# A change to a kernel

A Trainium2 kernel in raw Bass for eight cores. Each change is traced through the code before it is run; then its result is given, and at the end why.

## The inputs

From the reference program:

~~~python
kernel_name = 'mk_macaron_d1_jaxref_1024_1448ea'
def setup_inputs(seed: int = 0):
    np.random.seed(seed)
    _w = jnp.asarray
    def _L0_attn_setup():
        import jax, jax.numpy as jnp
        import numpy as np
        DIM = 1024
        DIM_HEAD = 128
        HEADS = 8
        DIM_INNER = DIM_HEAD * HEADS
        key = jax.random.key(seed)
        k_x, k_qkv, k_out = jax.random.split(key, 3)
        x = jax.random.normal(k_x, (2, 2048, DIM), dtype=jnp.float32)
        gamma = jnp.ones((DIM,), dtype=jnp.float32)
        w_qkv = jax.random.uniform(k_qkv, (DIM_INNER * 3, DIM), dtype=jnp.float32, minval=-1.0, maxval=1.0) / np.sqrt(DIM)
        w_out = jax.random.uniform(k_out, (DIM, DIM_INNER), dtype=jnp.float32, minval=-1.0, maxval=1.0) / np.sqrt(DIM_INNER)
        return {'x': x, 'gamma': gamma, 'w_qkv': w_qkv, 'w_out': w_out}
    _L0_attn_in = _L0_attn_setup()
    def _L0_ffn_setup():
        import jax, jax.numpy as jnp
        import numpy as np
        LORA_DIM = 16
        LORA_TOKEN_INDEX = 1
        B, S, D, H = (4, 2048, 1024, 4096)
        key = jax.random.key(seed)
        ks = jax.random.split(key, 6)
        x = jax.random.normal(ks[0], (B, S, D), dtype=jnp.float32)
        W1 = jax.random.normal(ks[1], (H, D), dtype=jnp.float32) * 0.02
        b1 = jnp.zeros((H,), dtype=jnp.float32)
        W2 = jax.random.normal(ks[2], (D, H), dtype=jnp.float32) * 0.02
        b2 = jnp.zeros((D,), dtype=jnp.float32)
        scale = jnp.asarray(0.001, dtype=jnp.float32)
        return {'x': x, 'W1': W1, 'b1': b1, 'W2': W2, 'b2': b2, 'scale': scale}
    _L0_ffn_in = _L0_ffn_setup()
    _d = {
        "L0_attn_x": _L0_attn_in["x"],
        "L0_attn_gamma": _L0_attn_in["gamma"],
        "L0_attn_w_qkv": _L0_attn_in["w_qkv"],
        "L0_attn_w_out": _L0_attn_in["w_out"],
        "L0_ffn_W1": _L0_ffn_in["W1"],
        "L0_ffn_b1": _L0_ffn_in["b1"],
        "L0_ffn_W2": _L0_ffn_in["W2"],
        "L0_ffn_b2": _L0_ffn_in["b2"],
        "L0_ffn_scale": _L0_ffn_in["scale"],
    }
    _x0 = _d["L0_attn_x"]
    _d["L0_attn_x"] = jax.random.normal(jax.random.fold_in(jax.random.key(seed), 1), (16, 2048, 1024), dtype=_x0.dtype)
    del _x0
    return _d
~~~

## The kernel

This version passes the check below. Parts that the changes do not touch are left out, as marked.

~~~python
import contextlib
import numpy as np
import ml_dtypes
import concourse.bass as bass
import concourse.mybir as mybir
F32 = mybir.dt.float32
BF16 = mybir.dt.bfloat16
AF = mybir.ActivationFunctionType
ALU = mybir.AluOpType
AX = mybir.AxisListType
bfnp = ml_dtypes.bfloat16
DM = 1024
S = 2048
BPC = 2
H = 4096
CC = 8
HC = 32
DH = 128
HEADS = 8
NHALF = 2
HPH = 4
SCALE_ATTN = DH ** -0.5
CUSH = 30.0
NT = 1024
LN_EPS = 1e-5
QO0, K0, V0 = 0, 5 * S, 8 * S
NSLAB = 24
SLABW = 4096
SM_B1, SM_GAM, SM_B2, SM_SCALE, SM_W = 0, HC, HC + CC, HC + 2 * CC, HC + 2 * CC + 1
def host_constants():
    c = {}
    c["ident_bf"] = np.eye(128, dtype=bfnp)
    j = np.arange(128)[None, :]
    k = np.arange(128)[:, None]
    c["tri_bf"] = np.where(j >= k, 1.0, 0.0).astype(bfnp)
    mask = np.zeros((128, 4), np.float32)
    for i in range(4):
        mask[32 * i, i] = 1.0
    c["mask_f32"] = mask
    return c
class Sig:
    def __init__(self, sem, step, known):
        self.sem, self.step, self.known = sem, step, known
        self.seen, self.n = {}, 0
    def up(self, key):
        self.n += self.step
        self.seen[key] = self.n
        return self.step
    def at(self, key):
        return self.known[key] if self.known is not None else 1
COMPUTE_SIGS = (
    "sum_mm", "sq_mm", "tr_mm", "even_mm", "h_mm", "w2_mm", "proj_mm", "nrm_mm", "s_mm", "rs_mm", "pv_mm", "op_mm",
    "sq", "musq", "lnv", "rstd", "lt_ev", "odd", "gelu", "w2_ev", "proj_ev", "proj_evd", "nsq", "bnd_mm", "nmask", "nln", "nsqrt", "exp", "b2h",
    "add", "var", "sub", "xnd", "res", "nmax", "nprod", "nneg", "recip", "hi", "lo", "comb", "take", "oaev", "mask", "tsub", "tok", "lq_ev", "addp", "ope", "resp", "resa", "wbt",
    "cst", "warm", "mcopy", "subp", "xnp", "sqa", "shi", "slo",
)
DMA_SIGS = ("ini", "late", "xp0", "xp1", "xp2", "xp3", "xr0", "xr1", "xr2", "xr3", "evw", "evq", "ev0", "ev1", "xs2", "fl0", "fl1", "wc0", "wc1", "wc2", "last") + tuple(
    f"xl{i}" for i in range(8)) + tuple(f"st{i}" for i in range(8))
def fresh(st, seq, ti):
    return ti == 0 and not (st == "f1" and seq > 0)
def quads(st, seq, ti):
    if fresh(st, seq, ti):
        return [(0, 0), (1, 0), (0, 1), (1, 1)] + [(q, nh) for q in range(2, 8) for nh in range(2)]
    return [(q, nh) for q in range(8) for nh in range(2)]
def chunk_steps(st, seq, ti, q, nh):
    if fresh(st, seq, ti) and q == 0 and (st == "f1" or nh == 1):
        return [(0, 1), (1, 2), (2, 3), (3, 4), (4, 5), (5, 6), (6, 8)]
    if fresh(st, seq, ti) and q == 1 and nh == 0:
        return [(0, 4), (4, 8)]
    return [(0, 8)]
def cold(st, seq, n0):
    return st == "f1" and seq == 0 and n0 < NT
def applied_by_pool(st, seq, n0, cc):
    return cold(st, seq, n0) and 4 <= cc < 7
def next_norms(st, seq, ti):
    if ti == 0:
        return (st, seq, NT), (st, seq, NT + 512)
    if st == "f1":
        return ("at", seq, 0), ("at", seq, 512)
    if seq + 1 < BPC:
        return ("f1", seq + 1, 0), ("f1", seq + 1, 512)
    return None
def weight_uses():
    out = []
    for seq in range(BPC):
        for st in ("f1", "at", "f2"):
            if st == "at":
                for hh, n in [(hh, n) for hh in range(NHALF) for n in (2, 0, 1)] + [(0, 3), (1, 3)]:
                    out.append((("at", seq, hh, n), 16 + hh * 4 + n))
                continue
            for ti in range(2):
                for q in range(8):
                    out.append((("w1", st, seq, ti, q), q))
                for oc in range(8):
                    out.append((("w2", st, seq, ti, oc), 8 + oc))
    return out
USES = weight_uses()
USE_NO = {name: n for n, (name, _) in enumerate(USES)}
FEED = [n for n, (name, _) in enumerate(USES) if name[0] != "at"]
AHEAD = 3
UNITS = [(h, qb) for h in range(HEADS) for qb in range(4)]
def even_on_pe(n):
    kind, st, seq, ti, j = USES[n][0]
    return kind == "w1" and fresh(st, seq, ti) and j < 2
def even_bank(n):
    kind, st, seq, ti, j = USES[n][0]
    return ((5, 4) if st == "f1" else (4, 6))[j]
FIRST = [("v", 0, t) for t in range(8)]
FIRST += [(kind, h, nb) for kind in "qk" for h in range(2) for nb in range(2)]
FIRST += [("q", 0, 2), ("k", 0, 2), ("q", 1, 2), ("k", 1, 2)] + [("v", 0, t) for t in range(8, 12)]
FIRST += [("q", 0, 3), ("k", 0, 3)] + [("v", 0, t) for t in range(12, 16)]
LATER = [("q", 1, 3), ("k", 1, 3)]
LATER += [(kind, h, nb) for kind, h in (("q", 2), ("k", 2), ("q", 3), ("k", 3), ("q", 4), ("k", 4)) for nb in range(4)]
LATER += [("v", 1, t) for t in range(16)]
PART0 = [("p0", qb, oc) for qb in (2, 3) for oc in range(CC)]
for _h in range(5, HEADS):
    LATER += [(kind, _h, nb) for kind in "qk" for nb in range(4)]
    LATER += [PART0.pop(0) for _ in range((4, 4, 2)[_h - 5])]
LATER += PART0
HALVES = [(6, 6, 6, 6)] + [(6, 4, 5, 5)] * 5 + [(6, 5, 5, 2), (3, 3, 8, 8)]
TAIL = [(qb, oc) for oc in range(CC) for qb in (1, 2)] + [(3, oc) for oc in range(CC)]
def tail_on_pool(qb, oc):
    return qb == 2 or (qb == 3 and oc % 2 == 1)
def gathered(qb):
    return qb >= 2
class Order:
    def __init__(self):
        self.items, self.now, self.due, self.open, self.norm_at = [], 0.0, [], False, 0.0
    def settle(self):
        later, held = [], False
        for t, item in sorted(self.due, key=lambda d: d[0]):
            if t <= self.now and not (self.open and item[0] in ("norm", "bound")) and not (held and item[0] == "sq"):
                self.items.append(item)
            else:
                held = held or item[0] == "norm"
                later.append((t, item))
        self.due = later
    def hurry(self, ui):
        self.items += [item for t, item in sorted(self.due, key=lambda d: d[0])
                       if item[0] in ("comb", "tail") and item[3] == ui]
        self.due = [d for d in self.due if not (d[1][0] in ("comb", "tail") and d[1][3] == ui)]
    def add(self, item, time):
        self.items.append(item)
        self.now += time
        self.settle()
    def after(self, time, item):
        self.due.append((self.now + time, item))
# ... lines 148 to 170 left out
        for half in range(2):
# ... lines 172 to 209 left out
SCHED = attn_order()
S_BANK = (0, 1, 2)
SUM_OF = {i[4]: (i[5], i[3] // 4) for i in SCHED if i[0] == "pv"}
LAST_G = {i[5]: i[4] for i in SCHED if i[0] == "pv"}
LAST_OF = {}
# ... lines 215 to 217 left out
LAST_PROJ = [i[1:4] for i in SCHED if i[0] == "proj"][-1]
def emit(tables):
    nc = bass.Bass("TRN2", target_bir_lowering=False)
    C = host_constants()
    xT = nc.dram_tensor("xT", [BPC, CC, 128, S], F32, kind="ExternalInput").ap()
    outT = nc.dram_tensor("outT", [BPC, CC, 128, S], F32, kind="ExternalOutput").ap()
    wall = nc.dram_tensor("wall", [NSLAB, 128, SLABW], F32, kind="ExternalInput").ap()
    smallh = nc.dram_tensor("smallh", [128, SM_W], F32, kind="ExternalInput").ap()
    evd = nc.dram_tensor("evd", [2, 2, 16, DM], BF16, kind="Internal").ap()
    consts = {k: nc.inline_tensor(v, name=k).ap() for k, v in C.items()}
    with contextlib.ExitStack() as ctx:
        def sb(name, shape, dtype):
            return ctx.enter_context(nc.sbuf_tensor(name, shape, dtype))
        R = sb("R", [128, CC * S], F32)
        arena = sb("arena", [128, HC * NT], BF16)
        xn = sb("xn", [128, CC * S], BF16)
# ... lines 234 to 260 left out
        F = [xn[:, 8192 + 4096 * i: 12288 + 4096 * i].bitcast(F32) for i in range(2)]
# ... lines 262 to 265 left out
        ps = [ctx.enter_context(nc.psum_tensor(f"ps{i}", [128, 512], F32)) for i in range(8)]
# ... lines 267 to 269 left out
        for name in COMPUTE_SIGS:
            g[name] = Sig(ctx.enter_context(nc.semaphore(name=name)), 1, tables.get(name))
        for name in DMA_SIGS:
            g[name] = Sig(ctx.enter_context(nc.semaphore(name=name)), 16, tables.get(name))
        def rsl(cc, t0, w=512):
            return R[:, cc * S + t0: cc * S + t0 + w]
        def xsl(st, cc, n0, w=512):
            slot = (n0 // 512) if st == "at" else (n0 // 512) % 2
            c0 = slot * 4096 + cc * 512 + n0 % 512
            return xn[:, c0:c0 + w]
        def h_act(hc, nh):
            return arena[:, hc * NT + nh * 512: hc * NT + (nh + 1) * 512]
# ... lines 282 to 298 left out
        def evicted(e, seq, kind, h, nb):
            name = evicter(kind, h)
            e.wait_ge(g[name].sem, g[name].at((seq, kind, h, nb)))
        def evicter(kind, h):
            return "proj_evd" if h >= (1 if kind == "v" else 2) else "proj_ev"
        def qcol(h, nb):
            return (QO0 + h * S if h < 5 else V0 + (h - 5) * S) + nb * 512
        def kcol(h, t0):
            return K0 + (h % 3) * S + t0
        def vcol(hh, kt):
            return V0 + hh * 4 * S + kt * 512
        def ln_places(st, n0):
            if (st, n0) == ("f2", 0):
                return rstd, tA, ps[7], 6, 7
            if (st, n0) == ("f2", 512):
                return tC, tC, tC, 7, 5
            if n0 % NT == 0:
                return tB, tA, rstd, 6, 7
            return tC, tC, tC, 5, 4 if (st, n0) == ("at", 1536) else 7
        def four_squares(st, seq, n0):
            return n0 < NT and st != "at" and fresh(st, seq, 0)
        def sq_place(st, seq, n0, cc):
            if four_squares(st, seq, n0):
                return xn[:, 4096 + (cc % 4) * 512: 4608 + (cc % 4) * 512]
            return sqt[:, (cc % 2) * 512:(cc % 2 + 1) * 512]
        def pooled(st, seq, n0):
            return not (n0 < NT and st != "at" and fresh(st, seq, 0))
        def split_mean(st, seq, n0):
            return pooled(st, seq, n0) and not (st == "at" and n0 >= NT)
        def square_sum(st, n0):
            return evt[3] if (st, n0) == ("at", 1536) else evt[2]
        def pool_sum(st, seq, n0):
            return (st == "f2" and n0 < NT) or (cold(st, seq, n0) and n0 > 0)
        def even_place(n):
            return ps[even_bank(n)] if even_on_pe(n) else ev[n % 2]
        def lt_place(st, seq):
            return xn[0:16, 6144:7168] if fresh(st, seq, 0) else sqt[0:16, :]
        def odd_at(st, seq):
            return oddc[(2 * seq + (st == "f2")) % 2]
# ... lines 338 to 351 left out
        def attn_slab(e, name):
            n = USE_NO[name]
            e.wait_ge(g[f"wc{n % 3}"].sem, g[f"wc{n % 3}"].at(n))
            return wb[n % 3]
        def tensor_program(pe):
            freed = {}
            def bank_free(b):
                if b in freed:
                    name, key = freed[b]
                    pe.wait_ge(g[name].sem, g[name].at(key))
            def ln_mean(st, seq, n0):
                k = (st, seq, n0)
                src, _, _, b, _ = ln_places(st, n0)
                bank_free(b)
                if pool_sum(st, seq, n0):
                    pe.wait_ge(g["addp"].sem, g["addp"].at((k, 6)))
                elif split_mean(st, seq, n0):
                    pe.wait_ge(g["shi"].sem, g["shi"].at(k))
                    pe.wait_ge(g["slo"].sem, g["slo"].at(k))
                    pe.matmul(ps[b][:, :], meanb[:, :], shi, start=True, stop=False)
                    pe.matmul(ps[b][:, :], meanb[:, :], slo, start=False, stop=True).then_inc(
                        g["sum_mm"].sem, g["sum_mm"].up(k))
                    freed[b] = ("sub", (k, CC - 1))
                    return
                else:
                    pe.wait_ge(g["add"].sem, g["add"].at((k, 6)))
                pe.matmul(ps[b][:, :], meanf[:, :], src[:, :], start=True, stop=True).then_inc(
                    g["sum_mm"].sem, g["sum_mm"].up(k))
                freed[b] = ("sub", (k, CC - 1))
            def ln_square(st, seq, n0, cc):
                k = (st, seq, n0)
                b = ln_places(st, n0)[4]
                if cc == 0:
                    bank_free(b)
                pe.wait_ge(g["sq"].sem, g["sq"].at((k, cc)))
                pe.matmul(ps[b][:, :], meanb[:, :], sq_place(st, seq, n0, cc), start=(cc == 0), stop=(cc == CC - 1)).then_inc(g["sq_mm"].sem, g["sq_mm"].up((k, cc)))
                freed[b] = ("xnd", (st, seq, n0, CC - 1)) if (st, n0) == ("f2", 0) else ("var", k)
            def ln_four(st, seq, n0, half):
                k = (st, seq, n0)
                b = ln_places(st, n0)[4]
                if half == 0:
                    bank_free(b)
                pe.wait_ge(g["sqa"].sem, g["sqa"].at((k, 4 * half + 3)))
                pe.matmul(ps[b][:, :], meanb[:, :], sqt[:, 512:1024], start=(half == 0), stop=(half == 1)).then_inc(
                    g["sq_mm"].sem, g["sq_mm"].up((k, 4 * half + 3)))
                freed[b] = ("var", k)
            def turn_tokens(st, seq):
                pe.wait_ge(g["tok"].sem, g["tok"].at((st, seq)))
                bank_free(token_bank[st])
                for cc in range(CC):
                    i = pe.transpose(token_rows[st][:, cc * 128:(cc + 1) * 128], tk[:, cc * 16:(cc + 1) * 16], ident[:, :])
                i.then_inc(g["tr_mm"].sem, g["tr_mm"].up((st, seq)))
                freed[token_bank[st]] = ("lq_ev", (st, seq))
            def even_row(n):
                _, st, seq, ti, j = USES[n][0]
                pe.wait_ge(g["lt_ev"].sem, g["lt_ev"].at((st, seq)))
                bank_free(even_bank(n))
                pe.matmul(ps[even_bank(n)][:, :], ident[0:16, 0:1].broadcast_to([16, 128]),
                          lt_place(st, seq)[:, j * 512:(j + 1) * 512], start=True, stop=True).then_inc(g["even_mm"].sem, g["even_mm"].up(n))
                freed[even_bank(n)] = ("wbt", (n, 1))
            def w2_side(st, seq, ti, n, t):
                norms = next_norms(st, seq, ti)
                if norms is None:
                    return
                a, b = norms
                for k, n1 in ((a, 2), (b, 7)):
                    if n == n1 and t == 1:
                        ln_four(*k, 0)
                    if n == n1 + 1 and t == 3:
                        ln_four(*k, 1)
                if st == "f1" and ti == 1:
                    for n0, half in {(11, 1): ((1024, 0),), (13, 0): ((1536, 0),), (15, 2): ((1024, 1),)}.get((n, t), ()):
                        ln_four("at", seq, n0, half)
                    if n == 15 and t == 1:
                        ln_mean("at", seq, 1024)
                if n == 3 and t == 1:
                    ln_mean(*a)
                if n == 5 and t == 1:
                    ln_mean(*b)
                if n == 11 and t == 1 and a[0] == "f1" and a[2] == 0:
                    turn_tokens("f1", a[1])
            def ffn(st, seq):
                f = (st, seq)
                for ti in range(2):
                    t0 = ti * NT
                    base = USE_NO[("w1", st, seq, ti, 0)]
                    for n, (q, nh) in enumerate(quads(st, seq, ti)):
                        use = base + q
                        wt = wb[use % 3]
                        n0 = t0 + nh * 512
                        steps = chunk_steps(st, seq, ti, q, nh)
                        if len(steps) == 1:
                            pe.wait_ge(g["xnd"].sem, g["xnd"].at((st, seq, n0, CC - 1)))
                        for c0, c1 in steps:
                            for i in range(4):
                                if c0 == 0:
                                    bank_free(i)
                                for cc in range(c0, c1):
                                    if i == 0 and cc % 4 == 0:
                                        pe.wait_ge(g["wbt"].sem, g["wbt"].at((use, cc // 4)))
                                    if i == 0 and len(steps) > 1:
                                        done = g["xnp" if applied_by_pool(st, seq, n0, cc) else "xnd"]
                                        pe.wait_ge(done.sem, done.at((st, seq, n0, cc)))
                                    m = pe.matmul(ps[i][:, :], wt[:, cc * 512 + i * 128: cc * 512 + (i + 1) * 128],
                                                  xsl(st, cc, n0), start=(cc == 0), stop=(cc == CC - 1))
                                if c1 == CC:
                                    m.then_inc(g["h_mm"].sem, g["h_mm"].up((f, ti, q, nh, i)))
                                    freed[i] = ("gelu", (f, ti, q, nh, i))
                            if cold(st, seq, n0) and n == 0:
                                for cc in {1: (4, 5), 2: (6, 7)}.get(c0, ()):
                                    ln_square(st, seq, 512, cc)
                                if c0 == 4:
                                    ln_mean(st, seq, 512)
                    for n in range(16):
                        oc, nh = n // 2, n % 2
                        use = USE_NO[("w2", st, seq, ti, oc)]
                        wt = wb[use % 3]
                        b = n % 4
                        bank_free(b)
                        pe.wait_ge(g["gelu"].sem, g["gelu"].at((f, ti, 7, nh, 3)))
                        for k in range(HC):
                            if k % 16 == 0:
                                pe.wait_ge(g["wbt"].sem, g["wbt"].at((use, k // 16)))
                            m = pe.matmul(ps[b][:, :], wt[:, k * 128:(k + 1) * 128], h_act(k // 4 + 8 * (k % 4), nh),
                                          start=(k == 0), stop=(k == HC - 1))
                            if k % 8 == 7:
                                if k == HC - 1:
                                    m.then_inc(g["w2_mm"].sem, g["w2_mm"].up((f, ti, oc, nh)))
                                w2_side(st, seq, ti, n, k // 8)
                        freed[b] = ("w2_ev", (f, ti, oc, nh))
            def warm(count):
                for _ in range(count):
                    pe.matmul(ps[0][:, :], meanb[:, :], shi, start=True, stop=True)
            def start():
                for cc in range(CC):
                    ln_square("f1", 0, 0, cc)
                ln_mean("f1", 0, 0)
                warm(16)
                pe.wait_ge(g["ini"].sem, g["ini"].at("all"))
                turn_tokens("f1", 0)
                warm(3)
                even_row(0)
                even_row(1)
                for cc in range(4):
                    ln_square("f1", 0, 512, cc)
                warm(6)
            def attn(seq):
                wo = {}
                def out_projection(qb, oc, b, f0, f1, first, last):
                    if oc == 0:
                        pe.wait_ge(g["oaev"].sem, g["oaev"].at((seq, (12 if f1 == HPH else 28) + qb)))
                    for f8 in range(f0, f1):
                        hh, fc = f8 // HPH, f8 % HPH
                        if hh not in wo:
                            wo[hh] = attn_slab(pe, ("at", seq, hh, 3))
                        o0 = qcol(f8, qb)
                        m = pe.matmul(ps[b][:, :], wo[hh][:, fc * 1024 + oc * 128: fc * 1024 + (oc + 1) * 128],
                                      arena[:, o0:o0 + 512], start=(first and f8 == f0), stop=(last and f8 == f1 - 1))
                    if last and f1 == HPH:
                        m.then_inc(g["op_mm"].sem, g["op_mm"].up((seq, "p0", qb, oc)))
                        freed[b] = ("resa", (seq, "p0", qb, oc))
                    elif last:
                        m.then_inc(g["op_mm"].sem, g["op_mm"].up((seq, qb, oc)))
                        freed[b] = ("ope" if tail_on_pool(qb, oc) else "resa", (seq, qb, oc))
                pe.wait_ge(g["late"].sem, g["late"].at("all"))
                turn, scoring, groups = 0, False, 0
                for item in SCHED:
                    what = item[0]
                    if what in ("proj", "op", "p0", "norm", "bound"):
                        rot = (6, 7) if scoring else (0, 1, 2)
                        b = rot[turn % len(rot)]
                    if what == "proj":
                        _, kind, h, nb, half = item
                        if half == 0:
                            if groups == 3:
                                ln_four("at", seq, 1536, 1)
                                ln_mean("at", seq, 1536)
                            groups += 1
                            bank_free(b)
                            wt = attn_slab(pe, ("at", seq, h // (1 if kind == "v" else 4), "qkv".index(kind)))
                            pe.wait_ge(g["xnd"].sem,
                                       g["xnd"].at(("at", seq, (nb // 4 if kind == "v" else nb) * 512, CC - 1)))
                        for cc in range(4 * half, 4 * half + 4):
                            if kind == "v":
                                m = pe.matmul(ps[b][:, :], xsl("at", cc, nb * 128, 128),
                                              wt[:, cc * 512:(cc + 1) * 512], start=(cc == 0), stop=(cc == CC - 1))
                            else:
                                c0 = cc * 512 + (h % 4) * 128
                                m = pe.matmul(ps[b][:, :], wt[:, c0:c0 + 128], xsl("at", cc, nb * 512),
                                              start=(cc == 0), stop=(cc == CC - 1))
                        if half == 1:
                            m.then_inc(g["proj_mm"].sem, g["proj_mm"].up((seq, kind, h, nb)))
                            freed[b] = (evicter(kind, h), (seq, kind, h, nb))
                            turn += 1
                    elif what == "op":
                        _, _, qb, oc, half = item
                        if half == 0:
                            bank_free(b)
                        out_projection(qb, oc, b, 4 * half, 4 * half + 4, half == 0, half == 1)
                        turn += half
                    elif what == "p0":
                        _, _, qb, oc, _ = item
                        bank_free(b)
                        out_projection(qb, oc, b, 0, HPH, True, True)
                        turn += 1
                    elif what == "norm":
# ... lines 558 to 643 left out
            pe.wait_ge(g["cst"].sem, g["cst"].at("all"))
            warm(14)
            for seq in range(BPC):
                if seq == 0:
# ... lines 648 to 651 left out
        def scalar_program(act):
            held = {}
            def free(name):
                for s, k in held.get(name, ()):
                    act.wait_ge(g[s].sem, g[s].at(k))
            def ln_square(st, seq, n0, cc):
                k = (st, seq, n0)
                r_ready(act, st, seq, n0, cc)
                slot = f"xq{cc % 4}" if four_squares(st, seq, n0) else f"sqt{cc % 2}"
                free(slot)
                act.activation(sq_place(st, seq, n0, cc), rsl(cc, n0), AF.Square).then_inc(g["sq"].sem, g["sq"].up((k, cc)))
                if not pooled(st, seq, n0) or cc % 4 == 3:
                    held[slot] = [("sq_mm", (k, cc))]
                else:
                    held[slot] = [("sqa", (k, max(cc, cc // 4 * 4 + 1)))]
            def ln_musq(st, seq, n0):
                k = (st, seq, n0)
                _, mus, _, b, _ = ln_places(st, n0)
                if mus is tA:
                    free("tA")
                act.wait_ge(g["sum_mm"].sem, g["sum_mm"].at(k))
                act.activation(mus[:, :], ps[b][:, :], AF.Square).then_inc(g["musq"].sem, g["musq"].up(k))
# ... lines 674 to 685 left out
            def ln_squares(st, seq, n0, cc0=0, cc1=CC):
                for cc in range(cc0, cc1):
                    ln_square(st, seq, n0, cc)
# ... lines 689 to 714 left out
            def front(st, seq):
                act.wait_ge(g["cst"].sem, g["cst"].at("warm"))
                act.activation(nrx[:, 0:1], nrx[:, 1:2], AF.Ln).then_inc(g["warm"].sem, g["warm"].up(0))
                ln_squares(st, seq, 0, 0, 4)
                ini = g["ini"]
# ... lines 720 to 735 left out
            def mean_copy(st, seq, n0):
                act.copy(evt[n0 // 512][:, :], ps[ln_places(st, n0)[3]][:, :]).then_inc(
                    g["mcopy"].sem, g["mcopy"].up((st, seq, n0)))
# ... lines 739 to 874 left out
        def vector_program(dve):
            held = {}
            def free(name):
                for s, k in held.get(name, ()):
                    dve.wait_ge(g[s].sem, g[s].at(k))
            def ln_add(st, seq, n0, j):
                k = (st, seq, n0)
                t = ln_places(st, n0)[0]
                if j == 0 and st != "at":
                    r_ready(dve, st, seq, n0, 0)
                if j == 0 or st == "at" or cold(st, seq, n0):
                    r_ready(dve, st, seq, n0, j + 1)
                if j == 0:
# ... lines 888 to 897 left out
            def ln_sum(st, seq, n0):
                for j in range(7):
                    ln_add(st, seq, n0, j)
            def ln_var(st, seq, n0):
                k = (st, seq, n0)
                dve.wait_ge(g["musq"].sem, g["musq"].at(k))
                dve.wait_ge(g["sq_mm"].sem, g["sq_mm"].at((k, CC - 1)))
                _, mus, _, _, b = ln_places(st, n0)
                dve.tensor_sub(mus[:, :], ps[b][:, :], mus[:, :]).then_inc(g["var"].sem, g["var"].up(k))
            def ln_one(st, seq, n0, cc):
                k = (st, seq, n0)
                _, _, dev, b, _ = ln_places(st, n0)
                if cc == 0:
                    dve.wait_ge(g["rstd"].sem, g["rstd"].at(k))
                    free("tB")
                    free("xn")
                t = tB if cc % 2 == 0 else tA
                mine = [c for c in range(cc) if c % 2 == cc % 2 and not applied_by_pool(st, seq, n0, c)]
                if mine:
                    dve.wait_ge(g["xnd"].sem, g["xnd"].at((st, seq, n0, mine[-1])))
                dve.tensor_sub(t[:, :], rsl(cc, n0), ps[b][:, :]).then_inc(g["sub"].sem, g["sub"].up((k, cc)))
                dve.wait_ge(g["sub"].sem, g["sub"].at((k, cc)))
                if st == "at":
                    i = dve.scalar_tensor_tensor(xsl(st, cc, n0), t[:, :], gamc[:, cc:cc + 1], dev[:, :], ALU.mult,
                                                 ALU.mult)
                else:
                    i = dve.tensor_mul(xsl(st, cc, n0), t[:, :], dev[:, :])
                i.then_inc(g["xnd"].sem, g["xnd"].up((st, seq, n0, cc)))
                held["tB"] = [("xnd", (st, seq, n0, CC - 1))]
                if dev is tC:
                    held["tC"] = [("xnd", (st, seq, n0, CC - 1))]
            def first_tokens(st, seq):
# ... lines 930 to 940 left out
                held["tk"] = [("tok", (st, seq)), ("tr_mm", (st, seq)), ("odd", (st, seq))]
            def ln_apply(st, seq, n0, c0=0):
                for cc in range(c0, CC):
                    if not applied_by_pool(st, seq, n0, cc):
                        ln_one(st, seq, n0, cc)
            def make(n, half):
                kind, st, seq, ti, j = USES[n][0]
                if half == 0:
                    if even_on_pe(n):
                        dve.wait_ge(g["even_mm"].sem, g["even_mm"].at(n))
                    else:
                        dve.wait_ge(g[f"ev{n % 2}"].sem, g[f"ev{n % 2}"].at(n))
                    dve.wait_ge(g["odd"].sem, g["odd"].at((st, seq)))
                    if n >= 3:
                        name, key = released(n - 3)
                        dve.wait_ge(g[name].sem, g[name].at(key))
                dve.wait_ge(g[f"fl{half}"].sem, g[f"fl{half}"].at(n))
                odd = odd_at(st, seq)
                i0 = j // 2 + (4 if kind == "w2" else 0)
                for k in range(4):
                    cc = half * 4 + k
                    i = dve.scalar_tensor_tensor(wb[n % 3][:, cc * 512:(cc + 1) * 512], even_place(n)[:, :],
                                                 odd[:, i0 * 8 + cc: i0 * 8 + cc + 1],
                                                 F[half][:, k * 512:(k + 1) * 512], ALU.mult, ALU.add)
                i.then_inc(g["wbt"].sem, g["wbt"].up((n, half)))
            def make_slab(n):
                make(n, 0)
                make(n, 1)
            def w2_side(st, seq, ti, n):
                norms = next_norms(st, seq, ti)
                if norms is not None:
                    a, b = norms
                    for j in range(4 * n, 4 * n + 4):
                        if j < 7:
                            ln_add(*a, j)
                        elif j < 14:
                            ln_add(*b, j - 7)
                    if n == 4:
                        ln_var(*a)
                    if n == 8:
                        ln_var(*b)
                    if n == 5 and a[0] == "f1" and a[2] == 0:
                        first_tokens("f1", a[1])
                    for c in (2 * (n - 5), 2 * (n - 5) + 1):
                        if 0 <= c < CC:
                            ln_one(*a, c)
                        if CC <= c < 2 * CC:
                            ln_one(*b, c - CC)
                if st == "f1" and ti == 1:
                    for j in {13: range(6), 14: (6,)}.get(n, ()):
                        ln_add("at", seq, 1024, j)
                    for j in {14: range(6), 15: (6,)}.get(n, ()):
                        ln_add("at", seq, 1536, j)
                    if n == 14:
                        ln_var("at", seq, 1024)
                ahead = USE_NO[("w2", st, seq, ti, 0)] + n // 2 + 2
                if ahead < len(USES) and USES[ahead][0][0] != "at":
                    make(ahead, n % 2)
            def ffn(st, seq):
                f = (st, seq)
                for ti in range(2):
                    t0 = ti * NT
                    base = USE_NO[("w1", st, seq, ti, 0)]
                    if fresh(st, seq, ti):
                        dve.wait_ge(g["evw"].sem, g["evw"].at((st, seq)))
                        if not cold(st, seq, 512):
                            ln_var(st, seq, 512)
                            make_slab(base + 1)
                        else:
                            make(base + 1, 0)
                            ln_one(st, seq, 512, 0)
                            make(base + 1, 1)
                        ln_apply(st, seq, 512, 1 if cold(st, seq, 512) else 0)
                        make_slab(base + 2)
                    for m in range(3 if fresh(st, seq, ti) else 2, 10):
                        make_slab(base + m)
                    held["xn"] = [("h_mm", (f, ti, 7, 1, 3))]
                    for n in range(16):
                        oc, nh = n // 2, n % 2
                        n0 = t0 + nh * 512
                        dve.wait_ge(g["w2_ev"].sem, g["w2_ev"].at((f, ti, oc, nh)))
                        dve.tensor_add(rsl(oc, n0), rsl(oc, n0), evt[n % 2][:, :]).then_inc(
                            g["res"].sem, g["res"].up((seq, st, oc, n0)))
                        w2_side(st, seq, ti, n)
            def start():
                ln_sum("f1", 0, 0)
                ln_var("f1", 0, 0)
                first_tokens("f1", 0)
                ln_one("f1", 0, 0, 0)
                ln_one("f1", 0, 0, 1)
                make(0, 0)
                ln_one("f1", 0, 0, 2)
                ln_one("f1", 0, 0, 3)
                make(0, 1)
                ln_one("f1", 0, 0, 7)
                ln_var("f1", 0, 512)
            def attn(seq):
                def residual(key, qb, oc, b):
                    dve.wait_ge(g["op_mm"].sem, g["op_mm"].at(key))
                    if key == (seq, 3, oc):
                        dve.wait_ge(g["resa"].sem, g["resa"].at((seq, "p0", 3, oc)))
                    dve.tensor_add(rsl(oc, qb * 512), rsl(oc, qb * 512), ps[b][:, :]).then_inc(
                        g["resa"].sem, g["resa"].up(key))
                for cc in range(CC):
                    ln_one("at", seq, 1024, cc)
                    if cc == 2:
                        ln_var("at", seq, 1536)
                ln_apply("at", seq, 1536)
                held["nsq"] = [("xnd", ("at", seq, 1536, CC - 1))]
                dve.wait_ge(g["late"].sem, g["late"].at("all"))
                turn, scoring = 0, False
                for item in SCHED:
                    what = item[0]
                    if what == "s" and not scoring:
                        scoring, turn = True, 0
                    if what in ("op", "p0", "norm", "bound"):
                        rot = (6, 7) if scoring else (0, 1, 2)
                        b = rot[turn % len(rot)]
                    if what == "proj" and item[4] == 1:
                        _, kind, h, nb, half = item
                        b = ((6, 7) if scoring else (0, 1, 2))[turn % (2 if scoring else 3)]
                        turn += 1
                        if evicter(kind, h) == "proj_evd":
                            dve.wait_ge(g["proj_mm"].sem, g["proj_mm"].at((seq, kind, h, nb)))
                            if kind == "q" and h >= 5 and nb == 0:
                                dve.wait_ge(g["pv_mm"].sem, g["pv_mm"].at((seq, LAST_G[15])))
                            if kind == "k" and h >= 3 and nb == 0:
                                dve.wait_ge(g["pv_mm"].sem, g["pv_mm"].at((seq, LAST_G[4 * (h - 3) + 3])))
                            if kind == "q":
                                i = dve.tensor_scalar_mul(arena[:, qcol(h, nb):qcol(h, nb) + 512], ps[b][:, :],
                                                          float(SCALE_ATTN))
                            else:
                                c0 = kcol(h, nb * 512) if kind == "k" else vcol(h, nb)
                                i = dve.tensor_copy(arena[:, c0:c0 + 512], ps[b][:, :])
                            i.then_inc(g["proj_evd"].sem, g["proj_evd"].up((seq, kind, h, nb)))
                    elif what == "op" and item[4] == 1:
                        turn += 1
                        residual((seq, item[2], item[3]), item[2], item[3], b)
                    elif what == "p0":
                        turn += 1
                        residual((seq, "p0", item[2], item[3]), item[2], item[3], b)
                    elif what == "sq":
                        _, kind, h, nb = item
                        evicted(dve, seq, kind, h, nb)
                        if nb == 0:
                            free("nsq")
                            held["nsq"] = [("nrm_mm", (seq, kind, h))]
                        c0 = qcol(h, nb) if kind == "q" else kcol(h, nb * 512)
                        dve.tensor_mul(nsq[nb], arena[:, c0:c0 + 512], arena[:, c0:c0 + 512]).then_inc(
                            g["nsq"].sem, g["nsq"].up((seq, kind, h, nb)))
                    elif what == "norm":
                        _, kind, h = item
                        w = "qk".index(kind)
                        turn += 1
                        dve.wait_ge(g["nrm_mm"].sem, g["nrm_mm"].at((seq, kind, h)))
                        dve.reduce_max(nrm[:, w:w + 1], ps[b][:, :], AX.X).then_inc(
# ... lines 1097 to 1136 left out
                for n, (qb, oc) in enumerate(TAIL):
# ... lines 1138 to 1140 left out
                    if (qb, oc) == (1, 1):
                        ln_var("f2", seq, 0)
                    if (qb, oc) == (1, 2):
                        first_tokens("f2", seq)
                    for cc in {(1, 3): (0, 1), (1, 4): (2, 3)}.get((qb, oc), ()):
                        ln_one("f2", seq, 0, cc)
                    if (qb, oc) == (1, 5):
                        make(slab, 0)
                    for cc in {(1, 5): (4,), (1, 6): (5, 6), (1, 7): (7,)}.get((qb, oc), ()):
                        ln_one("f2", seq, 0, cc)
                    if (qb, oc) == (3, 2):
                        make(slab, 1)
# ... lines 1153 to 1158 left out
        def gpsimd_program(pool):
            held = {}
            def attn_load(n):
                sig, key = released(n - 3)
                pool.wait_ge(g[sig].sem, g[sig].at(key))
                ld = g[f"wc{n % 3}"]
                pool.dma_start(wb[n % 3][:, :], wall[USES[n][1]], max_dma_last_dim=4096).then_inc(ld.sem, ld.up(n))
            def ln_add(st, seq, n0, j):
                k = (st, seq, n0)
                t = ln_places(st, n0)[0]
                if cold(st, seq, n0) and j == 0:
                    r_ready(pool, st, seq, n0, 0)
                r_ready(pool, st, seq, n0, j + 1)
# ... lines 1172 to 1178 left out
                i.then_inc(g["addp"].sem, g["addp"].up((k, j)))
            def ln_apply(st, seq, n0):
                dev = ln_places(st, n0)[2]
                pool.wait_ge(g["mcopy"].sem, g["mcopy"].at((st, seq, n0)))
                pool.wait_ge(g["rstd"].sem, g["rstd"].at((st, seq, n0)))
                if n0 > 0:
                    pool.wait_ge(g["even_mm"].sem, g["even_mm"].at(1))
                    pool.wait_ge(g["evw"].sem, g["evw"].at((st, seq)))
                for cc in range(CC):
                    if applied_by_pool(st, seq, n0, cc):
                        t = evt[2]
                        if held.get("t"):
                            pool.wait_ge(g["xnp"].sem, g["xnp"].at(held["t"]))
                        pool.tensor_sub(t[:, :], rsl(cc, n0), evt[n0 // 512][:, :]).then_inc(
                            g["subp"].sem, g["subp"].up((st, seq, n0, cc)))
                        pool.wait_ge(g["subp"].sem, g["subp"].at((st, seq, n0, cc)))
                        pool.tensor_mul(xsl(st, cc, n0), t[:, :], dev[:, :]).then_inc(
                            g["xnp"].sem, g["xnp"].up((st, seq, n0, cc)))
                        held["t"] = (st, seq, n0, cc)
            def start():
                cst = g["cst"]
                pool.memset(nrx[:, 0:4], 1.0).then_inc(cst.sem, cst.up("warm"))
                pool.memset(shi, 1.0)
                pool.memset(meanb[:, :], 1.0 / DM)
# ... lines 1203 to 1207 left out
                for j in range(7):
                    ln_add("f1", 0, 512, j)
                ln_apply("f1", 0, 0)
                ln_apply("f1", 0, 512)
            def add_squares(k, c0, c1):
                s = square_sum(k[0], k[2])
                for cc in range(c0, c1):
                    if cc % 4 == 0:
                        continue
# ... lines 1217 to 1257 left out
            def attn(seq):
                first = USE_NO[("at", seq, 0, 2)]
                slab_of = {("at", seq, hh, m): n for n, (name, _) in enumerate(USES) for hh in range(2) for m in range(4)
                           if name == ("at", seq, hh, m)}
                pool.wait_ge(g["late"].sem, g["late"].at("all"))
                for item in SCHED:
                    what = item[0]
                    if what == "proj":
                        _, kind, h, nb, half = item
                        m, hh = "qkv".index(kind), h // (1 if kind == "v" else 4)
                        n = slab_of[("at", seq, hh, m)] + 3
                        if LAST_OF[(m, hh)] == item and n < first + 8:
                            attn_load(n)
                    elif what == "s" and item[3] >= 4 * item[2]:
                        _, h, qb, kt, gi, ui = item
                        c0 = (gi % 8) * 512 + 128 * (kt - 4 * qb)
                        pool.wait_ge(g["exp"].sem, g["exp"].at((seq, gi)))
                        pool.tensor_mul(pb[:, c0:c0 + 128], pb[:, c0:c0 + 128], tri[:, :]).then_inc(
                            g["mask"].sem, g["mask"].up((seq, gi)))
                    elif what == "op" and item[4] == 0 and item[3] >= 2:
                        ln_add("f2", seq, 0, item[3] - 2)
                ln_add("f2", seq, 0, 6)
                for i, (qb, oc) in enumerate([t for t in TAIL if tail_on_pool(*t)]):
                    pool.wait_ge(g["ope"].sem, g["ope"].at((seq, qb, oc)))
                    pool.wait_ge(g["resa"].sem, g["resa"].at((seq, "p0", qb, oc)))
                    pool.tensor_add(rsl(oc, qb * 512), rsl(oc, qb * 512), evt[i % 4][:, :]).then_inc(
                        g["resp"].sem, g["resp"].up((seq, qb, oc)))
                    if qb == 2 and oc > 0:
                        ln_add("f2", seq, 512, oc - 1)
            start()
            for seq in range(BPC):
                f1(seq)
                attn(seq)
                for ti in range(2):
                    if seq + 1 == BPC and ti == 1:
                        continue
                    a, b = next_norms("f2", seq, ti)
                    add_squares(a, 0, 4)
                    for oc in range(CC):
                        if oc == 1:
                            split_sum(a)
                            add_squares(a, 4, 8)
                        if oc == 2:
                            split_sum(b)
                        if oc == 3:
                            add_squares(b, 0, 8)
                        pool.wait_ge(g["res"].sem, g["res"].at((seq, "f2", oc, ti * NT + 512)))
                        st = g[f"st{oc}"]
                        pool.dma_start(outT[seq][oc][:, ti * NT:(ti + 1) * NT], rsl(oc, ti * NT, NT)).then_inc(
                            st.sem, st.up((seq, ti)))
                        for back in range(CC):
                            if seq + 1 < BPC and (back == oc - 1 or back == oc == CC - 1):
                                st, ld = g[f"st{back}"], g[f"xl{back}"]
                                pool.wait_ge(st.sem, st.at((seq, ti)))
                                pool.dma_start(rsl(back, ti * NT, NT),
                                               xT[seq + 1][back][:, ti * NT:(ti + 1) * NT]).then_inc(
                                    ld.sem, ld.up((seq + 1, ti)))
            for oc in range(CC):
                pool.wait_ge(g[f"st{oc}"].sem, g[f"st{oc}"].n)
        def sync_program(sp):
            R3 = R[:, :].rearrange("p (cc s) -> p cc s", cc=CC)
            def x_block(blk):
                for c in range(4):
                    s = g[f"xr{c}" if blk else f"xp{c}"]
                    sp.dma_start(R3[:, 2 * c:2 * c + 2, blk * 512:(blk + 1) * 512],
                                 xT[0][2 * c:2 * c + 2, :, blk * 512:(blk + 1) * 512].rearrange(
                                     "c p s -> p c s")).then_inc(s.sem, s.up(c))
            def even_load(k, n):
                kind, st, seq, ti, j = USES[n][0]
                par, t, q = (2 * seq + (st == "f2")) % 2, 2 * (j // 2), 0
                sig = g["evw"]
                if kind == "w2":
                    t, q, sig = t + 8, 1, g["evq"]
                sp.wait_ge(sig.sem, sig.at((st, seq)))
                before = [m for m in FEED[:k] if m % 2 == n % 2 and not even_on_pe(m)]
                if before:
                    sp.wait_ge(g["wbt"].sem, g["wbt"].at((before[-1], 1)))
                ld = g[f"ev{n % 2}"]
                sp.dma_start(ev[n % 2][:, :],
                             evd[par][q][t:t + 1, (j % 2) * 512:(j % 2 + 1) * 512].broadcast_to([128, 512])).then_inc(
                    ld.sem, ld.up(n))
            x_block(0)
            for k, n in enumerate(FEED):
                name, slab = USES[n]
                if k == 1:
                    late = g["late"]
                    for dst, src in ((tri[:, :], consts["tri_bf"]), (cols[:, 2:6], consts["mask_f32"])):
                        sp.dma_start(dst, src).then_inc(late.sem, late.up("all"))
                if 2 <= k < 2 + CC:
                    s = g["xs2"]
                    sp.dma_start(rsl(k - 2, NT, NT), xT[0][k - 2][:, NT:S]).then_inc(s.sem, s.up(k - 2))
                if not even_on_pe(n):
                    even_load(k, n)
                for half in range(2):
                    if k > 0:
                        sp.wait_ge(g["wbt"].sem, g["wbt"].at((FEED[k - 1], half)))
                    if name[:2] == ("w1", "f2") and name[3:] == (0, 0):
                        sp.wait_ge(g["proj_mm"].sem, g["proj_mm"].at((name[2],) + LAST_PROJ))
                    ld = g[f"fl{half}"]
                    sp.dma_start(F[half][:, :], wall[slab][:, half * 2048:(half + 1) * 2048]).then_inc(ld.sem, ld.up(n))
                    if k == 0 and half == 0:
                        x_block(1)
            last = g["last"]
            for oc in range(CC):
                for nh in range(2):
                    n0 = NT + nh * 512
                    sp.wait_ge(g["res"].sem, g["res"].at((BPC - 1, "f2", oc, n0)))
                    sp.dma_start(outT[BPC - 1][oc][:, n0:n0 + 512], rsl(oc, n0)).then_inc(last.sem, last.up((oc, nh)))
            sp.wait_ge(last.sem, last.n)
        with nc.Block() as block:
            block.tensor(tensor_program)
            block.scalar(scalar_program)
            block.vector(vector_program)
            block.gpsimd(gpsimd_program)
            block.sync(sync_program)
        counts = {name: s.seen for name, s in g.items()}
    return nc, counts
def build():
    _, counts = emit({})
    nc, _ = emit(counts)
    return nc
def weight_slabs(w_qkv, w_out, w1, w2):
    f32 = np.float32
    out = np.empty((NSLAB, 128, SLABW), f32)
    out[0:8] = np.asarray(w1, f32).reshape(8, 512, CC, 128).transpose(0, 3, 2, 1).reshape(8, 128, SLABW)
    out[8:16] = np.asarray(w2, f32).reshape(CC, 128, 4, 8, 128).transpose(0, 4, 3, 2, 1).reshape(8, 128, SLABW)
    qkv = np.asarray(w_qkv, f32).reshape(3, 2, 512, CC, 128).transpose(1, 0, 4, 3, 2).reshape(2, 3, 128, SLABW)
    wo = np.asarray(w_out, f32).reshape(DM, 2, 4, 128).transpose(1, 3, 2, 0).reshape(2, 128, SLABW)
    for hh in range(NHALF):
        out[16 + hh * 4:19 + hh * 4] = qkv[hh]
        out[19 + hh * 4] = wo[hh]
    return out
def shard_inputs(L0_attn_x, L0_attn_gamma, L0_attn_w_qkv, L0_attn_w_out,
                 L0_ffn_W1, L0_ffn_b1, L0_ffn_W2, L0_ffn_b2, L0_ffn_scale):
    f32 = np.float32
    com = {
        "wall": weight_slabs(L0_attn_w_qkv, L0_attn_w_out, L0_ffn_W1, L0_ffn_W2),
        "smallh": np.ascontiguousarray(np.concatenate([
            np.asarray(L0_ffn_b1, f32).reshape(HC, 128).T,
            np.asarray(L0_attn_gamma, f32).reshape(CC, 128).T,
            np.asarray(L0_ffn_b2, f32).reshape(CC, 128).T,
            np.broadcast_to(np.asarray(L0_ffn_scale, f32).reshape(1, 1), (128, 1)),
        ], axis=1)),
    }
    x = np.asarray(L0_attn_x, f32)
    maps = []
    for core in range(x.shape[0] // BPC):
        xs = x[core * BPC:(core + 1) * BPC]
        xTc = np.ascontiguousarray(xs.transpose(0, 2, 1)).reshape(BPC, CC, 128, S)
        maps.append({**com, "xT": xTc})
    return maps
def gather_outputs(results):
    outs = []
    for r in results:
        o = np.asarray(r["outT"]).reshape(BPC, DM, S).transpose(0, 2, 1)
        outs.append(o)
    return np.ascontiguousarray(np.concatenate(outs, axis=0))
from concourse.bass_utils import run_bass_kernel_spmd
def kernel(**inputs):
    maps = shard_inputs(**inputs)
    nc = build()
    res = run_bass_kernel_spmd(nc, maps, core_ids=list(range(8)))
    return gather_outputs(res.results)
~~~

## The check

Each version is built for the chip and then run in the instruction-level simulator with its race detector on. The run must end, and the outputs must be finite and agree with the reference within bounds. A version can fail by a data race, a semaphore race, a deadlock, NaN or inf, wrong values, a read of memory that it has not written, or a refusal by the build. The simulator fills memory that was never written with NaN and refuses most reads of bytes that still belong to an earlier tile.

## Change 1, to the kernel above

~~~diff
--- before.py
+++ after.py
@@ -71,7 +71,7 @@
 def cold(st, seq, n0):
     return st == "f1" and seq == 0 and n0 < NT
 def applied_by_pool(st, seq, n0, cc):
-    return cold(st, seq, n0) and 4 <= cc < 7
+    return cold(st, seq, n0) and 3 <= cc < 7
 def next_norms(st, seq, ti):
     if ti == 0:
         return (st, seq, NT), (st, seq, NT + 512)
@@ -460,7 +460,7 @@
                             if cold(st, seq, n0) and n == 0:
                                 for cc in {1: (4, 5), 2: (6, 7)}.get(c0, ()):
                                     ln_square(st, seq, 512, cc)
-                                if c0 == 4:
+                                if c0 == 3:
                                     ln_mean(st, seq, 512)
                     for n in range(16):
                         oc, nh = n // 2, n % 2
@@ -494,7 +494,7 @@
                 even_row(1)
                 for cc in range(4):
                     ln_square("f1", 0, 512, cc)
-                warm(6)
+                warm(2)
             def attn(seq):
                 wo = {}
                 def out_projection(qb, oc, b, f0, f1, first, last):
@@ -1008,9 +1008,9 @@
                             make_slab(base + 1)
                         else:
                             make(base + 1, 0)
-                            ln_one(st, seq, 512, 0)
+                            ln_var(st, seq, 512)
                             make(base + 1, 1)
-                        ln_apply(st, seq, 512, 1 if cold(st, seq, 512) else 0)
+                        ln_apply(st, seq, 512)
                         make_slab(base + 2)
                     for m in range(3 if fresh(st, seq, ti) else 2, 10):
                         make_slab(base + m)
@@ -1033,7 +1033,6 @@
                 ln_one("f1", 0, 0, 3)
                 make(0, 1)
                 ln_one("f1", 0, 0, 7)
-                ln_var("f1", 0, 512)
             def attn(seq):
                 def residual(key, qb, oc, b):
                     dve.wait_ge(g["op_mm"].sem, g["op_mm"].at(key))
@@ -1337,6 +1336,7 @@
                              evd[par][q][t:t + 1, (j % 2) * 512:(j % 2 + 1) * 512].broadcast_to([128, 512])).then_inc(
                     ld.sem, ld.up(n))
             x_block(0)
+            x_block(1)
             for k, n in enumerate(FEED):
                 name, slab = USES[n]
                 if k == 1:
@@ -1355,8 +1355,6 @@
                         sp.wait_ge(g["proj_mm"].sem, g["proj_mm"].at((name[2],) + LAST_PROJ))
                     ld = g[f"fl{half}"]
                     sp.dma_start(F[half][:, :], wall[slab][:, half * 2048:(half + 1) * 2048]).then_inc(ld.sem, ld.up(n))
-                    if k == 0 and half == 0:
-                        x_block(1)
             last = g["last"]
             for oc in range(CC):
                 for nh in range(2):
~~~

### Trace

1. The hunks, in order.
 - `applied_by_pool`: the Pool range grows from cc 4..6 to 3..6, for (f1, seq 0, n0 = 0 and 512).
 - PE `ffn`: `ln_mean(st, seq, 512)` moves from chunk c0 == 4 to c0 == 3 (bank 5, `sum_mm`).
 - PE `start`: `warm(6)` becomes `warm(2)` (bank 0).
 - DVE `ffn`: the `ln_one(…, 512, 0)` between the two halves of slab 1 becomes `ln_var(…, 512)`, and `ln_apply` now starts at cc 0.
 - DVE `start`: the final `ln_var("f1", 0, 512)` is removed.
 - SP: `x_block(1)` moves from after the first F[0] load to before all weight loads (`xr0..3`).

2. Who consults `applied_by_pool`? There are four users: Pool `ln_apply`, DVE `ln_apply`, the `mine` list in `ln_one`, and the PE's choice of `xnp` or `xnd`. DVE `start` does not consult it. It calls `ln_one("f1", 0, 0, …)` directly with cc = 0, 1, 2, 3, 7. Before the change that list was the exact complement of 4, 5, 6. The diff keeps `ln_one("f1", 0, 0, 3)` as a context line, so does cc = 3 of block 0 now have two writers?

3. Pool side, n0 = 0. `for cc in range(CC): if applied_by_pool(...)` now yields 3, 4, 5, 6. At cc = 3, `pool.tensor_sub(evt[2], rsl(3, 0), evt[0])` is followed by `pool.tensor_mul(xsl(st, 3, 0), t, dev)`. `xsl("f1", 3, 0)` has slot 0, so c0 = 3*512 = 1536 and the write covers xn[:, 1536:2048]. Its waits are `mcopy` (0), `rstd` (0) and its own `subp`. The `even_mm` and `evw` waits apply only to n0 > 0.

4. DVE side, `ln_one("f1", 0, 0, 3)`. t = tA and mine = [1], so it waits on `xnd` (…, 1), subtracts, waits on `sub`, then runs `dve.tensor_mul(xsl(st, 3, 0), t, dev)`. That also writes xn[:, 1536:2048]. Its other waits are on DVE's own results and, at cc = 0, on `rstd` and, through `free("tB")`, on `sum_mm`. It never waits on `xnp` or `subp`.

5. Does anything order the two writes? Pool's `mcopy` comes from ACT's copy of the mean, and `rstd` is produced before either write. Before its first multiply, Pool does not wait on `xnd`, or on `wbt` of slab 0. The Pool's earlier `ln_add("f1", 0, 512, j)` calls have partly hidden lines, but they concern the block-512 sum, and their visible waits are on R. In the other direction, DVE's intervening `make(0, 0)` waits on `even_mm`, `odd` and `fl0`, none of which carries a Pool result for cc = 3. The PE's `even_row(0)` does not wait on `xnp`. The write-write pair stays unordered in the printed code.

6. Does the reader close it? In chunk (3, 4) of q = 0, nh = 0, `done = g["xnp" if applied_by_pool(...)]` now picks `xnp` (…, 0, 3). The PE is therefore ordered after the Pool write only. The `wbt` wait in that quad occurs at cc 0 (half 0) and cc 4 (half 1). In DVE order, `make(0, 0)` precedes `ln_one(3)` and `make(0, 1)` follows it. Chunk 3 runs with only half 0 waited on, so the four matmuls reading xn[:, 1536:2048] can overlap DVE's multiply. The prior wait in chunk 2, `xnd` (…, 2), also precedes `ln_one(3)`. This is a second unordered pair, PE read against DVE write.

7. Would the repeated write matter in value? DVE and Pool compute (x − mean)·rstd from equivalent fp32 inputs, so the numbers would be near equal. A harmless-looking value does not order the accesses, and the race detector looks at accesses.

8. tA at cc = 7: `mine` drops cc 3, so `ln_one(7)` waits only on `xnd` (…, 1). Its subtraction overwrites tA, which the cc = 3 multiply read, with `make(0, 1)` between them on the same queue. The Trainium skill's ScalarE/VectorE strict FIFO orders the starts; this is a read followed by a write. It adds nothing needed for a verdict.

9. Moved `ln_mean(512)`: does it deadlock? c0 = 3 exists in the step list, so it is issued once. `bank_free(5)` waits on `wbt` (0, 1), since `even_row(0)` used bank 5. DVE reaches `make(0, 1)` without needing `sum_mm` of 512. It also waits on `addp` (k, 6), which Pool produces before its `ln_apply`. PE chunk 3 needs `xnp` (0, 3), which needs block-0 statistics and the block-512 `ln_add` calls ahead of it on Pool. No cycle appears.

10. Moved `ln_var(512)`: it needs `musq` (from `sum_mm`) and `sq_mm` (512, 7). `ln_square` 6 and 7 are issued after chunk c0 = 2 and the mean after c0 = 3, both before slab 1 is needed by the PE. `make(1, 0)` before it needs `even_mm` (1), issued in `start`, and `fl0` (1), which waits on `wbt` (0, 0). `make(1, 1)` after it is first needed by the PE in quad (1, 0). DVE `evw` depends on token work whose lines are left out, but that wait keeps its place. ACT's hidden `front` order cannot be fully verified here; no printed line closes a cycle.

11. Block 512, cc = 3: DVE's `ln_apply` skips 3, so there is one writer, Pool, at xn[:, 5632:6144]. That region held square slot xq3. Pool waits on `rstd` (512), which follows `var`, which follows `sq_mm` (512, 7), so the PE's square reads are over. The token row at 6144:7168 does not overlap it. This place closes.

12. `warm(2)` only shortens filler matmuls into bank 0, and the later h matmul starts with `start=True` on the same engine. `x_block(1)` earlier keeps its four `xr` increments with the same keys and writes R columns 512..1023 of each chunk, which have no earlier user. Both close.

13. Weighing: the double writer of xn[:, 1536:2048] comes from printed code and does not depend on hidden lines. No semaphore orders DVE against Pool, and the PE waits for only one of them. The schedule changes themselves show no cycle. The forecast is that the race detector reports unordered accesses to this slice early in the first FFN.

Verdict before the run: it fails with a data race (chance of passing: 3 in 100).

### Result

The version failed with a data race.

~~~text
RaceCondition: Single-core race (core 0)
WRITE(xn) without proper synchronization with prior op READ(xn) which is PE instruction #78, but this WRITE is only synchronized with PE instructions through #51.
Prior Instruction I-152 :  PE Matmult out=[dt.float32@ps3_set:[[512, 128], [1, 512]]] in=[dt.bfloat16@xn_set+1536:[[16384, 128], [1, 512]], dt.bfloat16@wb0_set+1920:[[4096, 128], [1, 128]]] start_tensor_calc=False stop_tensor_calc=False tile_size=(128, 128) tile_position=(0, 0) 
Current Instruction I-21532 : DVE TensorTensor out=[dt.bfloat16@xn_set+1536:[[16384, 128], [1, 512]]] in=[dt.float32@tA_set:[[512, 128], [1, 512]], dt.float32@rstd_set:[[512, 128], [1, 512]]] op=AluOpType.mult  update:S[xnd]++1
~~~

## Trying a fix

Step 6 found this pair: PE #78 (I-152) reads xn+1536 into ps3 from wb0+1920 after the Pool's `xnp`; DVE I-21532, synchronized only through PE #51, writes the slice again. Dropping `ln_one("f1", 0, 0, 3)` leaves the Pool as the only writer, as the change intends.

~~~diff
--- before.py
+++ after.py
@@ -1031,5 +1031,4 @@
                 make(0, 0)
                 ln_one("f1", 0, 0, 2)
-                ln_one("f1", 0, 0, 3)
                 make(0, 1)
                 ln_one("f1", 0, 0, 7)
~~~

The start list becomes 0, 1, 2, 7, the complement of the Pool's 3 to 6, and the PE waits for `xnp` at cc 3. For tA, cc 7 waits on `xnd` of cc 1, its last DVE use. No printed wait names `xnd` of block 0 at cc 3. The remaining risk is a deadlock: `ln_var` of block 512 now follows the `evw` wait, and the ScalarE order in `front` is left out. Chance of passing: 85 in 100.

The patched version passed the check.

The run confirms that with the call gone the slice passes the detector, and that the `evw` deadlock, which the forecast guessed at from left-out ScalarE lines, does not occur; the patched version was not run on a chip. The patch cures the fault. It adds no wait and gives up no part of the change. The later `ln_apply` on DVE already asks `applied_by_pool`, and the printed code shows no other place to mend.

## Why change 1 failed

The deciding rule is that a wait orders a reader only after the increments that it counts and the work ordered before them; a second writer on another queue that is not among that work needs its own order against that read. The message shows such a write, and the overview page of the Trainium skill also calls unsynced concurrent access a real hazard. Before the change DVE was the only writer of cc 3, and the PE waited on `xnd` for it. On a chip the missing order is real, but by the code both writers compute (x − mean)·rstd, so whether results would suffer is not run and unclear.

The trace in hindsight. The forecast was right. Step 2 found the direct call that bypasses `applied_by_pool`, and step 6 found the reported pair. The double write by Pool and DVE in steps 3 to 5 follows from the code but is not named in the message; the patched version has one writer.

Steps 9 to 11 partly rested on left-out ScalarE lines (the rest of `front`, and the lines that raise `rstd`). The patched version keeps the moved mean, variance and x loads and the shorter `warm(2)`, and the simulator found no fault in them together; no run tested one of them alone.

To carry over. When a predicate that splits work between engines is widened, check every hand-written call list that repeats the old split without consulting it, and check for each slice that the reader's waits cover every writer whose data it reads, directly or through other waits, and that two writers of one slice are ordered.
